# Per-key-block completion counts for the attention weighted sums, and an even spread of the dense matmul pieces over the positions of a step

A Trainium2 kernel in raw Bass, reviewed for correctness before it was run.

## The reference

~~~python
import numpy as np
import jax
import jax.numpy as jnp
def _softmax(x, axis=-1):
    return jax.nn.softmax(x, axis=axis)
def _gelu(x):
    return jax.nn.gelu(x, approximate=True)
def _silu(x):
    return jax.nn.silu(x)
def _sigmoid(x):
    return jax.nn.sigmoid(x)
def _layernorm(x, axis=-1, eps=1e-05):
    m = jnp.mean(x, axis=axis, keepdims=True)
    v = jnp.var(x, axis=axis, keepdims=True)
    return (x - m) / jnp.sqrt(v + eps)
def _scatter_add(tgt, idx, src, axis=0):
    return tgt.at[idx].add(src)
def _segment_sum(src, seg, n):
    return jax.ops.segment_sum(src, seg, n)
kernel_name = 'mk_seq_preln_d1_jaxref_r8_35d602'
def setup_inputs(seed: int=0):
    np.random.seed(seed)
    _w = jnp.asarray
    def _L0_attn_setup():
        import jax, jax.numpy as jnp
        import numpy as np
        import math
        B, L, D, H = (32, 64, 512, 32)
        HD = D // H
        key = jax.random.key(seed)
        ks = jax.random.split(key, 9)
        s = 1.0 / math.sqrt(D)
        return {'x': jax.random.normal(ks[0], (B, L, D), jnp.float32), 'Wq': jax.random.normal(ks[1], (D, D), jnp.float32) * s, 'bq': jax.random.normal(ks[2], (D,), jnp.float32) * s, 'Wk': jax.random.normal(ks[3], (D, D), jnp.float32) * s, 'bk': jax.random.normal(ks[4], (D,), jnp.float32) * s, 'Wv': jax.random.normal(ks[5], (D, D), jnp.float32) * s, 'bv': jax.random.normal(ks[6], (D,), jnp.float32) * s, 'Wo': jax.random.normal(ks[7], (D, D), jnp.float32) * s, 'bo': jax.random.normal(ks[8], (D,), jnp.float32) * s}
    _L0_attn_in = _L0_attn_setup()
    def _L0_ffn_setup():
        import jax, jax.numpy as jnp
        import numpy as np
        EPS = 1e-05
        def _bitlinear(x, w):
            scale = jnp.mean(jnp.abs(w))
            q = jnp.round(jnp.clip(w / (scale + EPS), -1.0, 1.0))
            deq = q * scale
            return x @ deq.T
        key = jax.random.key(seed)
        k1, k2, k3, k4 = jax.random.split(key, 4)
        B, S, H, I = (4, 256, 512, 1376)
        return {'hidden_states': jax.random.normal(k1, (B, S, H), dtype=jnp.float32), 'w_gate': jax.random.normal(k2, (I, H), dtype=jnp.float32) * 0.02, 'w_up': jax.random.normal(k3, (I, H), dtype=jnp.float32) * 0.02, 'w_down': jax.random.normal(k4, (H, I), dtype=jnp.float32) * 0.02}
    _L0_ffn_in = _L0_ffn_setup()
    _d = {'L0_attn_x': _L0_attn_in['x'], 'L0_attn_Wq': _L0_attn_in['Wq'], 'L0_attn_bq': _L0_attn_in['bq'], 'L0_attn_Wk': _L0_attn_in['Wk'], 'L0_attn_bk': _L0_attn_in['bk'], 'L0_attn_Wv': _L0_attn_in['Wv'], 'L0_attn_bv': _L0_attn_in['bv'], 'L0_attn_Wo': _L0_attn_in['Wo'], 'L0_attn_bo': _L0_attn_in['bo'], 'L0_ffn_w_gate': _L0_ffn_in['w_gate'], 'L0_ffn_w_up': _L0_ffn_in['w_up'], 'L0_ffn_w_down': _L0_ffn_in['w_down']}
    _x0 = _d['L0_attn_x']
    _d['L0_attn_x'] = jax.random.normal(jax.random.fold_in(jax.random.key(seed), 1), (4, 512, 512), dtype=_x0.dtype)
    del _x0
    return _d
def reference(L0_attn_x, L0_attn_Wq, L0_attn_bq, L0_attn_Wk, L0_attn_bk, L0_attn_Wv, L0_attn_bv, L0_attn_Wo, L0_attn_bo, L0_ffn_w_gate, L0_ffn_w_up, L0_ffn_w_down):
    def _L0_attn_ref(x, Wq, bq, Wk, bk, Wv, bv, Wo, bo):
        import jax, jax.numpy as jnp
        import numpy as np
        import math
        B, L, D, H = (32, 64, 512, 32)
        HD = D // H
        b, l, d = x.shape
        h, hd = (H, HD)
        q = (x @ Wq.T + bq).reshape(b, l, h, hd).transpose(0, 2, 1, 3)
        k = (x @ Wk.T + bk).reshape(b, l, h, hd).transpose(0, 2, 1, 3)
        v = (x @ Wv.T + bv).reshape(b, l, h, hd).transpose(0, 2, 1, 3)
        scores = jnp.einsum('bhqd,bhkd->bhqk', q, k) / math.sqrt(hd)
        causal = jnp.tril(jnp.ones((l, l), bool))
        scores = jnp.where(causal, scores, -jnp.inf)
        att = jax.nn.softmax(scores, axis=-1)
        out = jnp.einsum('bhqk,bhkd->bhqd', att, v)
        out = out.transpose(0, 2, 1, 3).reshape(b, l, d)
        return out @ Wo.T + bo
    def _L0_ffn_ref(hidden_states, w_gate, w_up, w_down):
        import jax, jax.numpy as jnp
        import numpy as np
        EPS = 1e-05
        def _bitlinear(x, w):
            scale = jnp.mean(jnp.abs(w))
            q = jnp.round(jnp.clip(w / (scale + EPS), -1.0, 1.0))
            deq = q * scale
            return x @ deq.T
        gate = _bitlinear(hidden_states, w_gate)
        up = _bitlinear(hidden_states, w_up)
        inter = gate * up
        out = _bitlinear(inter, w_down)
        return out
    x = L0_attn_x
    x = x + _L0_attn_ref(_layernorm(x, axis=-1), L0_attn_Wq, L0_attn_bq, L0_attn_Wk, L0_attn_bk, L0_attn_Wv, L0_attn_bv, L0_attn_Wo, L0_attn_bo)
    x = x + _L0_ffn_ref(_layernorm(x, axis=-1), L0_ffn_w_gate, L0_ffn_w_up, L0_ffn_w_down)
    return x
_drawn_inputs = setup_inputs
def setup_inputs(seed=0):
    import zlib
    import numpy as np
    out = dict(_drawn_inputs(seed))
    spreads = {}
    factors = {'L0_attn_bq': 8.0, 'L0_attn_bk': 8.0}
    for name, (base, spread) in spreads.items():
        noise = np.random.default_rng([zlib.crc32(name.encode()), seed]).standard_normal(out[name].shape)
        drawn = base * np.exp(spread * noise) if base else spread * noise
        out[name] = jnp.asarray(drawn.astype(out[name].dtype))
    for name, factor in factors.items():
        out[name] = (out[name] * factor).astype(out[name].dtype)
    return out
~~~

## The kernel before

This version passed the check below.

Parts that the change does not touch are left out, as marked.

~~~python
import concourse.bass as bass
from concourse import mybir
from contextlib import ExitStack
F32 = mybir.dt.float32
F32R = mybir.dt.float32r
F16 = mybir.dt.float16
BF16 = mybir.dt.bfloat16
ALU = mybir.AluOpType
ACT = mybir.ActivationFunctionType
AX = mybir.AxisListType
P = 128
B, L, D = 4, 512, 512
H = 32
HD = D // H
I = 1376
NT = L // P
NC = D // P
NI = -(-I // P)
IR = I - (NI - 1) * P
HALF = L // 2
BLOCKS = D // P
QH = 4
QUADS = H // QH
SLOTS = 2
EPS = 1e-5
X2_SCALE = 64.0
INTER_SCALE = 2.0 ** -15
OUT_SCALE = 1.0 / (X2_SCALE * X2_SCALE * INTER_SCALE)
NEG = -1e30
MROW = 96
SEG = {0: (0, 0), 1: (512, 128), 3: (896, 384), 2: (1024, 256)}
PW = 1280
FILLS = 3 * QH
MAXES = 4 * QH
MAX_BANK, DENSE_BANK, SCORE_BANK, SUM_BANK = 0, 2, 4, 6
POS = 20
FILL_AT = {n: n for n in range(FILLS)}
MAX_AT = {n + 3: n for n in range(FILLS)}
M_AT, SUM_AT = 16, 17
EVEN_AT = 0
JOIN_AT = {1: ("den",), 2: ("num", "move"), 4: (0,), 6: (1,), 8: (2,), 10: (3,)}
JOIN = ("den", "num", "move", 0, 1, 2, 3)
DIVIDE_AT = 12
STEPS = [
    [("qk", 2), ("x2", 0), ("x2", 1), ("qk", 3), ("gu", 0), ("gu", 1)],
    [("gu", n) for n in range(2, 8)],
    [("qk", 4), ("qk", 5)] + [("gu", n) for n in range(8, 10)],
    [("gu", 10), ("x2", 2), ("x2", 3), ("dn", 0), ("dn", 1)],
    [("qk", 6), ("qk", 7)] + [("gu", n) for n in range(11, 12)],
    [("gu", n) for n in range(12, 17)],
    [("gu", n) for n in range(17, 22)],
    [("dn", 2), ("dn", 3)],
]
PIECES = {"xT": 1, "v": NC, "wo": NC, "qk": NC, "x2": 1, "gu": NC, "dn": NI}
FFN_KINDS = ("wo", "x2", "gu", "dn")
BEFORE = [("xT", n) for n in range(NC)] + [("qk", 0), ("qk", 1)] + [("v", n) for n in range(NT)]
def has(kind, attn, ffn):
    return ffn if kind in FFN_KINDS else attn
def dense_order(attn, ffn):
    order = BEFORE + [("wo", n) for n in range(NT)] + sum(STEPS, [])
    return [u for u in order if has(u[0], attn, ffn)]
def placed(t, attn, ffn):
    pieces = [(u, c) for u in STEPS[t] if has(u[0], attn, ffn) for c in range(PIECES[u[0]])]
    at = [[] for _ in range(POS)]
    for n, piece in enumerate(pieces):
        at[n * POS // max(len(pieces), POS)].append(piece)
    return at
def finished(t, attn, ffn, lag=0):
    at = [[] for _ in range(QUADS * POS)]
    for step in range(QUADS):
        for pos, pieces in enumerate(placed(step, attn, ffn)):
            at[min(step * POS + pos + lag, len(at) - 1)] += [u for u, c in pieces if c == PIECES[u[0]] - 1]
    return at[t * POS:t * POS + POS]
def start(attn, ffn):
    pieces = [(u, c) for u in BEFORE[-NT:] + [("wo", n) for n in range(NT)] if has(u[0], attn, ffn) for c in range(NC)]
    every = 2 if ffn else 1
    seq, fills = [], 0
    for n, (u, c) in enumerate(pieces):
        seq.append((u[0], u[1], c))
        if attn and n >= NC and (n - NC) % every == every - 1 and fills < FILLS:
            seq.append(("max", fills, 0))
            fills += 1
            if fills == FILLS:
                at = len(seq) + 1
    if attn:
        seq.insert(at, ("m", 0, 0))
    return seq
RAW = ([(0, c, 1, P, I) for c in range(NC)] + [(1, c, 1, P, I) for c in range(NC)]
       + [(2, c, 2, P, D) for c in range(0, NI - 1, 2)] + [(2, NI - 1, 1, IR, D)])
RAW_RING = 3
SUMS = {-1: range(0, 2), 0: range(2, 6), 1: range(6, 10), 2: range(10, 14)}
SUM_AT_POS = (3, 8, 13, 18)
TERNARY = {3: range(0, 2), 4: range(2, 5), 5: range(5, 8), 6: range(8, 11), 7: range(11, 14)}
POOL_TERNARY_AT, DVE_TERNARY_AT = (2, 8, 13), (8, 13, 18)
THR_AT = max(SUMS)
def raw_at(table, places, t, pos):
    return [n for n, at in zip(table.get(t, ()), places) if at == pos]
def preln_block(nc, x, wq, bq, wk, bk, wv, bv, wo, bo, wg, wu, wd, out):
    ctx = ExitStack()
    with ctx:
        def sb(name, shape, dt, where=ctx):
            return where.enter_context(nc.sbuf_tensor(name, shape, dt))
        def sem(name):
            return ctx.enter_context(nc.semaphore(name))
        wq_sb = sb("wq_sb", [P, NC, D], F32)
        wk_sb = sb("wk_sb", [P, NC, D], F32)
        wv_sb = sb("wv_sb", [P, NC, D], F32)
        wo_sb = sb("wo_sb", [P, NC, D], F32)
        tg = sb("tg", [P, NC, I], F16)
        tu = sb("tu", [P, NC, I], F16)
        td = sb("td", [P, NI, D], F16)
        bq_sb = sb("bq_sb", [P, BLOCKS], F32)
        bk_sb = sb("bk_sb", [P, BLOCKS], F32)
        bv_sb = sb("bv_sb", [P, D], F32)
        bo_sb = sb("bo_sb", [P, D], F32)
        ident = sb("ident", [P, P], F32)
        ident_b = sb("ident_b", [P, P], BF16)
        future = sb("future", [P, P], BF16)
        ones = sb("ones", [P, P], F32)
        is_even = sb("is_even", [P, 1], F32)
        is_odd = sb("is_odd", [P, 1], F32)
        minus_half = sb("minus_half", [P, NT], F32)
        absum = sb("absum", [P, len(RAW)], F32)
        wscale = sb("wscale", [P, 3], F32)
        wthr = sb("wthr", [P, 3], F32)
        wnthr = sb("wnthr", [P, 3], F32)
        fscale = sb("fscale", [P, 2], F32)
        xa = sb("xa", [P, NT, D], F32)
        xr = sb("xr", [P, NT, D], F32)
        stats = sb("stats", [P, NT, 6], F32)
        mv = sb("mv", [P, NT, 2], F32)
        rstd = sb("rstd", [P, NT, 1], F32)
        xT = sb("xT", [P, NC, L], F32)
        v_aug = sb("v_aug", [P, NT, H // 2, 64], F32)
        qstk = [sb(f"qstk{s}", [P, QH, L], F32R) for s in range(SLOTS)]
        kstk = [sb(f"kstk{s}", [P, QH, L], F32R) for s in range(SLOTS)]
        qk_hi = [sb(f"{n}_hi", [P, L], F32R) for n in "qk"]
        qk_lo = [sb(f"{n}_lo", [P, L], F32R) for n in "qk"]
        mx = [sb(f"mx{s}", [P, NT, QH], F32) for s in range(2)]
        mneg = sb("mneg", [QH, L], F32R)
        probs = sb("probs", [P, QH, PW], F32)
# ... lines 142 to 153 left out
        ps = ctx.enter_context(nc.psum_tensor("ps", [P, 8, 512], F32))
# ... lines 155 to 191 left out
        probs_masked = sem("probs_masked")
        sums_done = sem("sums_done")
        even_parts = sem("even_parts")
        parts_joined = sem("parts_joined")
# ... lines 196 to 223 left out
        def load_raw(eng, n):
            m, c, k, rows, cols = RAW[n % len(RAW)]
            wait(eng, raw_summed, min(n - RAW_RING + 1, len(RAW)))
            wait(eng, ternary, n - RAW_RING + 1 - len(RAW))
            src = (wg, wu, wd)[m]
            src = src[P * c:P * (c + k - 1) + rows, :].rearrange("(k p) n -> p k n", p=rows)
# ... lines 230 to 233 left out
        def _(sp):
# ... lines 235 to 241 left out
            def stack(j, t):
                s, blk, e = t % SLOTS, t // 2, t % 2
                wait(sp, lo_ready, j * 2 * BLOCKS + 2 * blk + 2, sp_alone)
                wait(sp, scores_ready, (j * QUADS + t - SLOTS + 1) * FILLS)
                for n, (qs, ks) in enumerate(((qk_hi[0], qk_hi[1]), (qk_lo[0], qk_hi[1]), (qk_hi[0], qk_lo[1]), (qk_lo[0], qk_lo[1]))):
                    for stk, part in ((qstk, qs), (kstk, ks)):
                        sp.dma_start(stk[s][HD * n:HD * n + HD, :, :].bitcast(F32),
                                     part[64 * e:64 * e + 64, :].bitcast(F32)).then_inc(stack_ready[s], 16)
            def iteration(j, attn, ffn):
                first = isinstance(j, int) and attn
                if attn:
# ... lines 253 to 257 left out
                for t in range(QUADS):
                    if attn and t + 2 < QUADS:
                        stack(j, t + 2)
                    if first and t == 2:
                        sp.dma_start(xr[:], x_v[0]).then_inc(xr_loaded, 16)
                        sp.dma_start(wo_sb[:], wo.rearrange("(c p) n -> p c n", p=P)).then_inc(wo_loaded, 16)
                    for n in TERNARY.get(t, ()) if first else ():
                        if n + RAW_RING < len(RAW):
                            load_raw(sp, len(RAW) + n + RAW_RING)
                    if attn and t == 4:
                        if ffn:
                            wait(sp, x2_ps, (j - 1) * NT + NT, sp_alone)
                            sp.dma_start(xa[:], x_v[(j + 1) % B]).then_inc(xa_loaded, 16)
                        else:
                            wait(sp, xT_ps, NC)
                            sp.dma_start(xa[:], x_v[1]).then_inc(xa_loaded, 16)
                if ffn:
                    wait(sp, y_ready, j * NT + 2, sp_alone)
                    sp.dma_start(out_v[j - 1], xr[:]).then_inc(stored, 16)
# ... lines 277 to 284 left out
        def _(g):
# ... lines 286 to 328 left out
            g.wait_ge(bias_loaded, 64)
            def mask(j, t, n):
                h, f = divmod(n, 3)
                wait(g, exp_done, (j * QUADS + t) * FILLS + n + 1, pool_alone)
                at = SEG[(0, 1, 3)[f]][0]
                k = (1, 1, 2)[f]
                v = probs[:, h, at:at + k * P].rearrange("p (a q) -> p a q", a=k)
                pool.affine_select(out=v, in_=v, compare_op=ALU.is_ge, fill=0.0, base=0,
                                   pattern=[[0, k], [1, P]], channel_multiplier=-1).then_inc(probs_masked, 1)
            def divide(j, blk):
                if blk == 0:
                    wait(g, wo_ps, j * NT)
                for tt in range(NT):
                    wait(g, rden_ready, (j * BLOCKS + blk) * NT + tt + 1)
                    part = slice(P * tt, P * tt + P)
                    pool.tensor_tensor(aT[:, blk, part], num[:, part], den[:, part], ALU.mult).then_inc(aT_ready, 1)
            def parts(i, n):
                half, ch = divmod(n, NI)
                m = P if ch < NI - 1 else IR
                wait(g, inter_ready, i * 2 * NI + n + 1)
                g.sem_inc(pool_alone, 1)
                pool.tensor_copy(ih[0:m, ch, :], inter[n % 2][0:m, :]).then_inc(ih_ready, 1)
                wait(g, ih_ready, i * 2 * NI + n + 1)
                pool.tensor_tensor(il[0:m, ch, :], inter[n % 2][0:m, :], ih[0:m, ch, :], ALU.subtract).then_inc(il_ready, 1)
            def iteration(j, attn, ffn):
                first = isinstance(j, int) and attn
                if ffn:
                    divide(j - 1, BLOCKS - 1)
                    wait(g, xr_loaded, 16 * j)
                    for tt in range(NT):
                        pool.tensor_tensor(xr[:, tt, :], xr[:, tt, :], bo_sb[:], ALU.add).then_inc(xbo_ready, 1)
                    rsqrt(2 * j + 1, X2_SCALE)
                for t in range(QUADS):
                    done = finished(t, attn, ffn, 2)
                    for pos in range(POS):
                        if attn and pos in FILL_AT:
                            mask(j, t, FILL_AT[pos])
                        for kind, n in done[pos]:
                            if kind == "gu":
                                parts(j - 1, n)
                        if attn and pos == DIVIDE_AT and t % 2 == 0 and t:
                            divide(j, t // 2 - 1)
                        for n in raw_at(TERNARY, POOL_TERNARY_AT, t, pos) if first else ():
                            m, c, k, rows, cols = RAW[n]
                            l = n + len(RAW)
                            wait(g, raw_loaded[l % RAW_RING], 16 * (l // RAW_RING + 1))
                            wait(g, thr_step, THR_STEPS)
                            pool.tensor_scalar((tg, tu, td)[m][0:rows, c:c + k, :],
                                               raw[l % RAW_RING][0:rows, 0:k * cols].rearrange("p (k n) -> p k n", k=k),
                                               wnthr[0:rows, m:m + 1], None, ALU.is_lt).then_inc(negatives, 1)
                    if attn and t == 6:
                        rsqrt(2 * j + 2, 1.0)
            iteration(0, True, False)
            with g.Fori(1, B) as j:
                iteration(j, True, True)
            iteration(B, False, True)
        @block.scalar
        def _(a):
            act = nc.scalar
            def high_part(j, n):
                blk, k = divmod(n, 2)
                wait(a, qk_ps, j * 2 * BLOCKS + n + 1)
                for s in range(SLOTS):
                    wait(a, stack_ready[s], 128 * (j * QUADS // SLOTS + blk))
                act.activation(qk_hi[k][:], ps[:, dense_bank["qk", n], :], ACT.Identity,
                               bias=(bq_sb, bk_sb)[k][:, blk:blk + 1]).then_inc(hi_ready, 1)
            def max_row(j, t):
                wait(a, m_ps, j * QUADS + t + 1)
                wait(a, mrow_ready, 16 * (j * QUADS + t))
                act.activation(mneg[:], ps[0:QH, m_bank(t), :], ACT.Copy, scale=-1.0).then_inc(mneg_ready, 1)
                wait(a, mneg_ready, j * QUADS + t + 1)
                a.dma_start(qstk[t % SLOTS][MROW:MROW + 1, :, :].bitcast(F32), mneg[:].bitcast(F32)).then_inc(mrow_ready, 16)
            def exps(j, t, n):
                h, f = divmod(n, 3)
                wait(a, scores_ready, (j * QUADS + t) * FILLS + n + 1)
                if n == 0:
                    wait(a, sums_done, j * QUADS + t)
                lo, hi = ((0, 512), (0, 384), (128, 512))[f]
                at = SEG[(0, 1, 3)[f]][0]
                act.activation(probs[:, h, at:at + hi - lo], ps[:, SCORE_BANK + n % 2, lo:hi], ACT.Exp,
                               scale=HD ** -0.5).then_inc(exp_done, 1)
            def even_heads(j, blk):
                wait(a, sums_done, j * QUADS + 2 * blk + 2)
                wait(a, aT_ready, (j * BLOCKS + blk) * NT)
                act.activation(num[:], ps[:, SUM_BANK, :], ACT.Copy, scale=is_even[:]).then_inc(even_parts, 1)
                act.activation(den[:], ps[:, SUM_BANK, :], ACT.Copy, scale=is_odd[:]).then_inc(even_parts, 1)
            def gate(i, n):
                m = P if n % NI < NI - 1 else IR
                wait(a, gu_ps, i * 2 * NI + n + 1)
                if n >= 2:
                    wait(a, inter_ready, i * 2 * NI + n - 1)
                act.activation(gate_s[n % 2][0:m, :], ps[0:m, dense_bank["gu", n], 0:HALF], ACT.Copy,
                               scale=INTER_SCALE).then_inc(gate_ready, 1)
            def magnitudes(n):
                m, c, k, rows, cols = RAW[n]
                a.wait_ge(raw_loaded[n % RAW_RING], 16 * (n // RAW_RING + 1))
                act.activation((tg, tu, td)[m][0:rows, c:c + k, :],
                               raw[n % RAW_RING][0:rows, 0:k * cols].rearrange("p (k n) -> p k n", k=k),
                               ACT.Abs, accum_out=absum[0:rows, n:n + 1]).then_inc(raw_summed, 1)
                load_raw(a, n + RAW_RING)
            def x2_high(i, n):
                wait(a, x2_ps, i * NT + n + 1)
                c = 2 * (n % 2)
                act.activation(x2h[:, c:c + 2, :], ps[:, dense_bank["x2", n], :].rearrange("p (c t) -> p c t", c=2),
                               ACT.Copy).then_inc(x2h_ready, 1)
            def iteration(j, attn, ffn):
                first = isinstance(j, int) and attn
                if attn:
                    for c in (0, 1):
                        wait(a, xT_ps, j * NC + c + 1)
                        act.activation(xT[:, c, :], ps[:, dense_bank["xT", c], :], ACT.Copy).then_inc(xT_act, 1)
                    high_part(j, 0)
                    high_part(j, 1)
                if first:
                    a.wait_ge(const_ready, CONSTS)
                if ffn:
                    even_heads(j - 1, BLOCKS - 1)
                if attn:
                    max_row(j, 0)
                for n in SUMS[-1] if first else ():
                    magnitudes(n)
                for t in range(QUADS):
                    done = finished(t, attn, ffn)
                    for pos in range(POS):
                        if attn and pos in FILL_AT:
                            exps(j, t, FILL_AT[pos])
                        for kind, n in done[pos]:
                            if kind == "qk":
                                high_part(j, n)
                            elif kind == "x2":
                                x2_high(j - 1, n)
                            elif kind == "gu":
                                gate(j - 1, n)
                        if attn and pos == EVEN_AT and t % 2 == 0 and t:
                            even_heads(j, t // 2 - 1)
                        if attn and pos == M_AT and t + 1 < QUADS:
                            max_row(j, t + 1)
                        for n in raw_at(SUMS, SUM_AT_POS, t, pos) if first else ():
                            magnitudes(n)
            a.wait_ge(bias_loaded, 64)
            dense_bank = banks(True, False)
            iteration(0, True, False)
            dense_bank = banks(True, True)
            with a.Fori(1, B) as j:
                iteration(j, True, True)
            dense_bank = banks(False, True)
            iteration(B, False, True)
        @block.vector
        def _(v):
            dve = nc.vector
            def moments(count):
                for tt in range(NT):
                    wait(v, stats_ready, (count - 1) * NT + tt + 1, dve_alone)
                    dve.bn_aggr(mv[:, tt, :], stats[:, tt, :]).then_inc(mv_ready, 1)
            def normalise(count, src, dst, ready):
                wait(v, rstd_ready, count)
                for tt in range(NT):
                    dve.tensor_scalar(dst[:, tt, :], src[:, tt, :], mv[:, tt, 0:1], rstd[:, tt, :],
                                      ALU.subtract, ALU.mult).then_inc(ready, 1)
            def low_part(j, n):
                blk, k = divmod(n, 2)
                wait(v, hi_ready, j * 2 * BLOCKS + n + 1)
                dve.scalar_tensor_tensor(out=qk_lo[k][:], in0=ps[:, dense_bank["qk", n], :],
                                         scalar=(bq_sb, bk_sb)[k][:, blk:blk + 1], in1=qk_hi[k][:].bitcast(F32),
                                         op0=ALU.add, op1=ALU.subtract).then_inc(lo_ready, 1)
            def maxima(j, t, n):
                h, u = divmod(n, 3)
                wait(v, max_ps, (j * QUADS + t) * FILLS + n + 1)
                for i, lo, hi in (((3, 0, 512),), ((2, 0, 384),), ((1, 0, 256), (0, 256, 384)))[u]:
                    dve.reduce_max(mx[t % 2][:, i, h:h + 1], ps[:, max_bank(t, n), lo:hi], AX.X).then_inc(max_ready, 1)
            def join(j, blk, pieces):
                for what in pieces:
                    if what == "den":
                        wait(v, even_parts, j * 2 * BLOCKS + 2 * blk + 2)
                        dve.scalar_tensor_tensor(out=den[:], in0=ps[:, SUM_BANK + 1, :], scalar=is_even[:], in1=den[:],
                                                 op0=ALU.mult, op1=ALU.add).then_inc(parts_joined, 1)
# ... lines 505 to 507 left out
                    elif what == "move":
                        wait(v, parts_joined, j * 2 * BLOCKS + 2 * blk + 2, dve_alone)
                        dve.stream_shuffle(den[:], den[:], [(i + HD) % 32 for i in range(32)]).then_inc(den_moved, 1)
                    else:
                        if what == 0:
                            wait(v, den_moved, j * BLOCKS + blk + 1)
                        part = den[:, P * what:P * what + P]
                        dve.reciprocal(part, part).then_inc(rden_ready, 1)
# ... lines 516 to 528 left out
            def product(i, n):
                m = P if n % NI < NI - 1 else IR
                wait(v, gate_ready, i * 2 * NI + n + 1)
                if n >= 2:
# ... lines 533 to 564 left out
            def make_ternary(n):
                m, c, k, rows, cols = RAW[n]
                l = n + len(RAW)
                t = (tg, tu, td)[m][0:rows, c:c + k, :]
                v.wait_ge(negatives, n + 1)
                dve.scalar_tensor_tensor(out=t, in0=raw[l % RAW_RING][0:rows, 0:k * cols].rearrange("p (k n) -> p k n", k=k),
                                         scalar=wthr[0:rows, m:m + 1], in1=t, op0=ALU.is_gt, op1=ALU.subtract).then_inc(ternary, 1)
            def iteration(j, attn, ffn):
                first = isinstance(j, int) and attn
                if attn:
# ... lines 575 to 579 left out
                if first:
                    v.wait_ge(const_ready, CONSTS)
                if ffn:
                    join(j - 1, BLOCKS - 1, JOIN)
                for kind, n, c in start(attn, ffn):
                    if kind == "max":
                        maxima(j, 0, n)
                    elif kind == "v" and c == NC - 1:
                        values(j, n)
                    elif kind == "wo" and c == NC - 1:
                        residual(j - 1, n)
                if ffn:
                    moments(2 * j + 1)
                    normalise(2 * j + 1, xr, xa, xn2_ready)
                for t in range(QUADS):
                    done = finished(t, attn, ffn, 1)
                    if first and t == THR_AT + 1:
                        thresholds()
                    if attn and t == QUADS - 1:
                        normalise(2 * j + 2, xa, xa, xn_ready)
                    for pos in range(POS):
                        if attn and pos in MAX_AT and t + 1 < QUADS:
                            maxima(j, t + 1, MAX_AT[pos])
# ... lines 603 to 611 left out
                        if attn and pos in JOIN_AT and t % 2 == 0 and t:
                            join(j, t // 2 - 1, JOIN_AT[pos])
                        for n in raw_at(TERNARY, DVE_TERNARY_AT, t, pos) if first else ():
                            make_ternary(n)
                    if attn and t == 5:
# ... lines 617 to 636 left out
        def _(pe):
            mm = nc.tensor.matmul
            def read_by(j, u):
                kind, n = u
                i = j - 1
                return {
                    "xT": lambda: (xT_act, j * 2 + n + 1) if n < 2 else (xT_dve, j * 2 + n - 1),
                    "qk": lambda: (lo_ready, j * 2 * BLOCKS + n + 1),
                    "v": lambda: (v_ready, j * 2 * NT + 2 * n + 2),
# ... lines 646 to 650 left out
            def dense(j, u, c):
                kind, n = u
                bank = dense_bank[u]
                at = order.index(u)
                if c == 0:
                    if at >= 2:
                        wait(pe, *read_by(j, order[at - 2]))
                    else:
                        wait(pe, y_ready, (j - 1) * NT + at + 1)
                if kind == "xT":
                    if n == 0:
# ... lines 662 to 665 left out
                elif kind == "qk":
                    blk, k = divmod(n, 2)
                    if n == 0 and c == 0:
                        wait(pe, xT_act, 2 * j + 2)
                        wait(pe, xT_dve, 2 * j + 2)
                    i = mm(ps[:, bank, :], (wq_sb, wk_sb)[k][:, c, P * blk:P * blk + P], xT[:, c, :],
                           start=(c == 0), stop=(c == NC - 1))
                    if c == NC - 1:
# ... lines 674 to 680 left out
                        wait(pe, aT_ready, (j * BLOCKS - 1) * NT + n + 1)
                    i = mm(ps[:, bank, :], aT[:, c, P * n:P * n + P], wo_sb[:, c, :], start=(c == 0), stop=(c == NC - 1))
                    if c == NC - 1:
                        i.then_inc(wo_ps, 1)
                elif kind == "x2":
                    half, cc = divmod(n, 2)
                    if n == 0:
                        wait(pe, xn2_ready, j * NT)
                    for k in range(2):
                        for tt in range(2):
                            i = nc.tensor.transpose(ps[:, bank, HALF * k + P * tt:HALF * k + P * tt + P],
                                                    xa[:, 2 * half + tt, P * (2 * cc + k):P * (2 * cc + k) + P], ident[:])
                    i.then_inc(x2_ps, 1)
                elif kind == "gu":
                    half, ch = divmod(n, NI)
                    m = P if ch < NI - 1 else IR
                    if ch == 0 and c == 0:
                        wait(pe, x2l_ready, (j - 1) * NT + 2 * half + 2)
                    k, c0 = divmod(c, 2)
                    for cc in (2 * c0, 2 * c0 + 1):
                        for part in (x2h, x2l):
                            i = mm(ps[0:m, bank, HALF * k:HALF * k + HALF], (tg, tu)[k][:, cc, P * ch:P * ch + m],
                                   part[:, cc, :], start=(cc == 0 and part is x2h), stop=(cc == NC - 1 and part is x2l))
                    if c == NC - 1:
                        i.then_inc(gu_ps, 1)
                else:
                    half, tt = divmod(n, 2)
                    m = P if c < NI - 1 else IR
                    wait(pe, il_ready, (j - 1) * 2 * NI + NI * half + c + 1)
                    for part in (ih, il):
                        i = mm(ps[:, bank, :], part[0:m, c, P * tt:P * tt + P], td[0:m, c, :],
                               start=(c == 0 and part is ih), stop=(c == NI - 1 and part is il))
                    if c == NI - 1:
                        i.then_inc(dn_ps, 1)
            def max_fill(j, t, n):
                h, u = divmod(n, 3)
                s = t % SLOTS
                if n == 0:
                    wait(pe, stack_ready[s], 128 * (j * QUADS // SLOTS + t // SLOTS + 1))
                    wait(pe, max_ready, (j * QUADS + t) * MAXES)
                    wait(pe, mneg_ready, j * QUADS + t)
                elif n >= 2:
                    wait(pe, max_ready, (j * QUADS + t) * MAXES + READS[n - 2])
                for qb, at, k in (((3, 0, 512),), ((2, 0, 384),), ((1, 0, 256), (0, 256, 256)))[u]:
                    mm(ps[:, max_bank(t, n), at:at + k], qstk[s][0:MROW, h, P * qb:P * qb + P], kstk[s][0:MROW, h, 0:k],
                       start=True, stop=False)
                    i = mm(ps[:, max_bank(t, n), at + P * qb:at + P * qb + P], ident_b[:], future[:], start=False, stop=True)
                i.then_inc(max_ps, 1)
            def max_rows(j, t):
                wait(pe, max_ready, (j * QUADS + t + 1) * MAXES)
                for qb in range(NT):
                    i = nc.tensor.transpose(ps[0:QH, m_bank(t), P * qb:P * qb + P], mx[t % 2][:, qb, :], ident[:])
                i.then_inc(m_ps, 1)
            def fill(j, t, n):
                h, f = divmod(n, 3)
                wait(pe, exp_done, (j * QUADS + t) * FILLS + n - 1)
                s = t % SLOTS
                if n == 0:
                    wait(pe, mrow_ready, 16 * (j * QUADS + t + 1))
                q, k = qstk[s][0:MROW + 1, h, :], kstk[s][0:MROW + 1, h, :]
                for kb, q0, at in (((0, 0, 0),), ((1, 128, 0),), ((3, 256, 0), (2, 256, 256)))[f]:
                    i = mm(ps[:, SCORE_BANK + n % 2, at:at + L - q0], k[:, P * kb:P * kb + P], q[:, q0:L], start=True, stop=True)
                i.then_inc(scores_ready, 1)
            def weighted_sums(j, t):
                blk, e = divmod(t, 2)
                wait(pe, probs_masked, (j * QUADS + t + 1) * FILLS)
                if t == 0:
                    wait(pe, v_ready, (j + 1) * 2 * NT)
                if e == 0:
                    wait(pe, parts_joined, (j * BLOCKS + blk) * 2)
                for n, kb in enumerate((0, 1, 3, 2)):
                    at, q0 = SEG[kb]
                    for h in range(QH):
                        i = mm(ps[32 * h:32 * h + 32, SUM_BANK + e, q0:L], v_aug[:, kb, QH * blk + h, 32 * e:32 * e + 32],
                               probs[:, h, at:at + L - q0], start=(n == 0), stop=(n == NT - 1))
                i.then_inc(sums_done, 1)
            def iteration(j, attn, ffn):
                first = isinstance(j, int) and attn
                for u in BEFORE[:-NT] if attn else ():
                    for c in range(PIECES[u[0]]):
                        dense(j, u, c)
                if first:
                    pe.wait_ge(wv_loaded, 16)
                for kind, n, c in start(attn, ffn):
                    if kind == "max":
                        if first and n == 0:
                            pe.wait_ge(const_ready, CONSTS)
                        max_fill(j, 0, n)
                    elif kind == "m":
                        max_rows(j, 0)
                    else:
                        dense(j, (kind, n), c)
                if first:
                    pe.wait_ge(wqk_loaded, 32)
                for t in range(QUADS):
                    pieces = placed(t, attn, ffn)
                    for pos in range(POS):
                        if attn and pos in FILL_AT:
                            fill(j, t, FILL_AT[pos])
                        if attn and pos in MAX_AT and t + 1 < QUADS:
                            max_fill(j, t + 1, MAX_AT[pos])
                        for u, c in pieces[pos]:
                            dense(j, u, c)
                        if attn and pos == M_AT and t + 1 < QUADS:
                            max_rows(j, t + 1)
                        if attn and pos == SUM_AT:
                            weighted_sums(j, t)
                    if first and t == THR_AT:
                        pe.wait_ge(raw_summed, len(RAW))
                        pe.wait_ge(max_ready, (t + 2) * MAXES)
                        pe.wait_ge(mneg_ready, t + 2)
                        mm(ps[:, MAX_BANK + 1, 0:len(RAW)], ones[:], absum[:], start=True, stop=True).then_inc(sums_ready, 1)
                        pe.wait_ge(thr_step, 3)
                if first:
                    pe.wait_ge(wo_loaded, 16)
                    pe.wait_ge(ternary, len(RAW))
            pe.wait_ge(const_ready, IDENT_STEPS)
            pe.wait_ge(wqk0_loaded, 32)
            dense_bank, order = banks(True, False), dense_order(True, False)
            iteration(0, True, False)
            dense_bank, order = banks(True, True), dense_order(True, True)
            with pe.Fori(1, B) as j:
                iteration(j, True, True)
            dense_bank, order = banks(False, True), dense_order(False, True)
            iteration(B, False, True)
def banks(attn, ffn):
    return {u: DENSE_BANK + n % 2 for n, u in enumerate(dense_order(attn, ffn))}
def max_bank(t, n):
    return MAX_BANK + (t * (FILLS + 1) + n) % 2
def m_bank(t):
    return max_bank(t, FILLS)
READS = [sum(2 if k % 3 == 2 else 1 for k in range(n + 1)) for n in range(FILLS)]
THR_STEPS = 8
IDENT_STEPS = 3
CONSTS = 1 + 8 + 2 * (P // 32) + 1 + 3 * SLOTS + 1
_INS = ["x", "wq", "bq", "wk", "bk", "wv", "bv", "wo", "bo", "wg", "wu", "wd"]
def kernel(L0_attn_x, L0_attn_Wq, L0_attn_bq, L0_attn_Wk, L0_attn_bk, L0_attn_Wv, L0_attn_bv, L0_attn_Wo, L0_attn_bo,
           L0_ffn_w_gate, L0_ffn_w_up, L0_ffn_w_down):
    import numpy as np
    import concourse.bacc as bacc
    from concourse.bass_utils import run_bass_kernel_spmd
    def rows(w):
        w = np.asarray(w)
        r = w.reshape((BLOCKS, QH, 2, HD) + w.shape[1:])
        return np.ascontiguousarray(np.moveaxis(r, (2, 3, 1), (1, 2, 3)).reshape(w.shape))
    t = lambda w: np.ascontiguousarray(np.asarray(w).T)
    arrays = {
        "x": np.asarray(L0_attn_x), "wq": t(rows(L0_attn_Wq)), "bq": t(rows(L0_attn_bq).reshape(BLOCKS, P)), "wk": t(rows(L0_attn_Wk)),
        "bk": t(rows(L0_attn_bk).reshape(BLOCKS, P)), "wv": t(L0_attn_Wv), "bv": np.asarray(L0_attn_bv), "wo": t(L0_attn_Wo),
        "bo": np.asarray(L0_attn_bo), "wg": t(L0_ffn_w_gate), "wu": t(L0_ffn_w_up), "wd": t(L0_ffn_w_down),
    }
    nc = bacc.Bacc("TRN2", target_bir_lowering=False, num_devices=1)
    aps = [nc.dram_tensor(f"in_{n}", arrays[n].shape, mybir.dt.from_np(arrays[n].dtype), kind="ExternalInput").ap() for n in _INS]
    out = nc.dram_tensor("out", (B, L, D), F32, kind="ExternalOutput").ap()
# ... lines 835 to 838 left out
~~~

## The change

The weighted sums on the tensor engine now signal after each of the four key blocks instead of once per quad. The exps of the next quad then wait only for the key blocks whose part of `probs` they overwrite. In iterations that carry the FFN, the dense pieces of a step are spread evenly over all 20 positions even when there are fewer than 20, so that they fill gaps between score fills more evenly. The other engines take their positions from the same `placed` table through `finished`.

~~~diff
--- before.py
+++ after.py
@@ -62,9 +62,9 @@
 def placed(t, attn, ffn):
     pieces = [(u, c) for u in STEPS[t] if has(u[0], attn, ffn) for c in range(PIECES[u[0]])]
     at = [[] for _ in range(POS)]
     for n, piece in enumerate(pieces):
-        at[n * POS // max(len(pieces), POS)].append(piece)
+        at[n * POS // (len(pieces) if ffn else POS)].append(piece)
     return at
 def finished(t, attn, ffn, lag=0):
     at = [[] for _ in range(QUADS * POS)]
     for step in range(QUADS):
@@ -400,16 +400,16 @@
                 a.dma_start(qstk[t % SLOTS][MROW:MROW + 1, :, :].bitcast(F32), mneg[:].bitcast(F32)).then_inc(mrow_ready, 16)
             def exps(j, t, n):
                 h, f = divmod(n, 3)
                 wait(a, scores_ready, (j * QUADS + t) * FILLS + n + 1)
-                if n == 0:
-                    wait(a, sums_done, j * QUADS + t)
+                if n < 3:
+                    wait(a, sums_done, (j * QUADS + t - 1) * NT + (1, 2, 4)[n])
                 lo, hi = ((0, 512), (0, 384), (128, 512))[f]
                 at = SEG[(0, 1, 3)[f]][0]
                 act.activation(probs[:, h, at:at + hi - lo], ps[:, SCORE_BANK + n % 2, lo:hi], ACT.Exp,
                                scale=HD ** -0.5).then_inc(exp_done, 1)
             def even_heads(j, blk):
-                wait(a, sums_done, j * QUADS + 2 * blk + 2)
+                wait(a, sums_done, (j * QUADS + 2 * blk + 2) * NT)
                 wait(a, aT_ready, (j * BLOCKS + blk) * NT)
                 act.activation(num[:], ps[:, SUM_BANK, :], ACT.Copy, scale=is_even[:]).then_inc(even_parts, 1)
                 act.activation(den[:], ps[:, SUM_BANK, :], ACT.Copy, scale=is_odd[:]).then_inc(even_parts, 1)
             def gate(i, n):
@@ -752,9 +752,9 @@
                     at, q0 = SEG[kb]
                     for h in range(QH):
                         i = mm(ps[32 * h:32 * h + 32, SUM_BANK + e, q0:L], v_aug[:, kb, QH * blk + h, 32 * e:32 * e + 32],
                                probs[:, h, at:at + L - q0], start=(n == 0), stop=(n == NT - 1))
-                i.then_inc(sums_done, 1)
+                    i.then_inc(sums_done, 1)
             def iteration(j, attn, ffn):
                 first = isinstance(j, int) and attn
                 for u in BEFORE[:-NT] if attn else ():
                     for c in range(PIECES[u[0]]):
~~~

## The check

The check is the build for the chip, then a run in the instruction-level simulator with its race detector on. The run must end, and the outputs must be finite and agree with the reference within bounds. The ways it can end:

A. it passes
B. a data race: two accesses to the same memory (SBUF, PSUM or DRAM) that nothing orders, a PSUM bank conflict among them
C. a semaphore race: a wait that different increments can meet, or an increment or clear that is not ordered with a wait and can change what the wait sees
D. deadlock or hang: instructions wait on each other for ever, whether the build finds the cycle, the simulator stops, or the run times out
E. NaN or inf turns up in an output or on the way
F. wrong values: finite, but they differ from the reference by more than the check allows
G. a read of memory that was never written or still holds another tile's data, or an access out of bounds
H. the build refuses the kernel: no space, an operand or instruction that the hardware rules do not allow, or a check of the builder such as low-precision accumulation
I. the chip stops the program with an error

## The review, before the run

**`sums_done` counts.** `i.then_inc(sums_done, 1)` now stands inside `for n, kb`, so each quad gives 4 increments, in the order kb 0, 1, 3, 2. An iteration gives 32 and the kernel 128. Only the tensor engine increments it, in program order, so each count has one meaning.

- `even_heads` waits for `(j * QUADS + 2 * blk + 2) * NT`. That covers both quads of the block in full before ScalarE reads `SUM_BANK`. For the last block, called with `j - 1`, it is 32j, exactly what has been issued.
- `join` on VectorE reads `SUM_BANK + 1` behind `even_parts`, so it inherits this wait.
- The visible code has no other wait on `sums_done`.

**`probs` reuse.** Columns 0:512 hold kb 0, 512:896 hold kb 1, and 896:1280 hold kb 3 then kb 2. Exp n=0 overwrites kb 0 and waits for 1. n=1 overwrites kb 1 and waits for 2. n=2 overwrites kb 3 and kb 2 and waits for 4.

- Each increment follows all four heads' matmuls, so exps with n >= 3 are covered by the waits of n < 3, since ScalarE is in order.
- `scores_ready` of `fill(t, 0)` also follows `weighted_sums(t-1)` on the tensor engine.
- Pool's masks of t-1 finished before those sums, by `wait(pe, probs_masked, ...)`. The masks of t follow `exp_done`.

**Edge values.** At j=0, t=0 the waits are -3, -2 and 0. The `wait` helper already gets negative values, for example in `load_raw` and in `fill` with n=0. At j=1, t=0 they are 29, 30 and 32, against 32 issued by iteration 0. The new waits are never stricter than the old one for the last quad, so they add no cycle.

**`placed`.** With `ffn`, `n * POS // len(pieces)` stays below 20 and no step is empty. Without `ffn` there are at most 8 pieces, placed at n as before. Only steps 0 (18 pieces), 2 (16) and 4 (12) move in the joint iteration. Unit order is unchanged, so `dense_order`, `banks` and the `order[at - 2]` waits still match.

**Deadlock after the move.** This is the least trusted place, since all queues are in order.

- Step 0: qk3 ends at position 10, gu0 at 14, gu1 at 18. gu1 starts at 15 and needs `lo_ready` of qk3, made by VectorE at 11. gu3 starts in step 1 at 3 and needs product 1, at step 0 position 19.
- Pool's `parts` for gu1 slips to step 1 position 0, behind `mask(j,1,0)`. That mask needs exp and fill 0 of step 1, neither of which needs `parts`. Product 3, at position 6, comes later.
- Step 2: qk4 ends at 3, qk5 at 8, gu8 at 13, gu9 at 18. `parts(9)` runs at step 3 position 0. dn0's piece c=9 is at position 10.
- Step 4: qk6 ends at 5, qk7 at 11, gu11 at 18. `low_part(7)` runs at 12. SP's `stack(j, 6)` also needs step 4's last fill, at 11. The first user, `max_fill(j, 6, 0)`, is at step 5 position 3.
- gu12 and gu13 wait for qk7 (step 4, position 12) and gu11 (step 4, position 19), both earlier.
- In the FFN-only iteration there are no fills, so only the unchanged unit order counts.

**Buffers whose users moved.**

- `qk_hi` and `qk_lo` are guarded by `stack_ready` and `lo_ready`.
- `gate_s` is guarded by `inter_ready`. `ih`/`il` are rewritten only after later gu matmuls, which follow the dn reads on the tensor engine. `x2h` is likewise rewritten behind `x2_ps`.
- `inter` reuse lies in omitted, unchanged lines of `product`, and the unit order behind it is the same.
- Each dense PSUM bank is freed by its last reader before unit n+2 starts.

**PSUM accumulation.** The `start` flags and the order of matmuls within each group are unchanged. Weighted sums, scores, maxima and dense groups use separate banks, so a gu group left open across `weighted_sums` is harmless.

**Numerics and layout.** No operand, shape or dtype changes.

A 92%, B 2%, C 1%, D 3%, E 0.3%, F 1%, G 0.2%, H 0.4%, I 0.1%.

Forecast: A

## The result

The version passed the check.

## Which parts matter

Each of these was run through the same check:

- the change without its part at lines 404 to 405 (from `if n == 0:`) of the kernel before: passed the check
- the change without its part at lines 411 to 411 (from `wait(a, sums_done, j * QUADS + 2 * blk + 2)`) of the kernel before: passed the check
- the change without its part at lines 756 to 756 (from `i.then_inc(sums_done, 1)`) of the kernel before: deadlocked ("DeadlockException: Deadlock detected! / simulate(): machine quiescent with 20 timeline(s) still parked — deadlock: /   core 0 I-1823: parked on SemWait { wait: SyncWait { sync_type: semaphore, id: 144, ant_name: Some("sums_done"), wait_mode: sem_ge_imm, wait_value: Some(2), wait_reg: None }, receive_overhead_ns: 8 }")

## Why

**The new waits need the moved increment, and a run shows it.** With `i.then_inc(sums_done, 1)` left outside the key-block loop, each quad gives one increment. The parked wait has value 2. The formula `(j * QUADS + t - 1) * NT + (1, 2, 4)[n]` gives 2 only for j=0, t=1, n=1, and `even_heads` asks for at least 8.

In code order, the tensor engine issues `weighted_sums(0, 0)` at position 17 of step 0, which brings the count to 1. Step 1's fills come next, and `weighted_sums(0, 1)` stands at position 17 of step 1. ScalarE stands at `exps(0, 1, 1)` and waits for 2. The next increment is in `weighted_sums(0, 1)`, which waits for `probs_masked` 24 and so for 24 exps. Before that, `fill(0, 1, 3)` waits for `exp_done` 14, and ScalarE has given 13. ScalarE therefore waits for the tensor engine, and the tensor engine for ScalarE. With the increment inside the loop, quad 0 gives 4 and the wait is met.

**Reuse of `probs`.** The new waits are right: kb order 0, 1, 3, 2 and `SEG` make exp 0 need one block, exp 1 two, and exp 2 all four. They are not the only thing that keeps the accesses in order, though. The run with the old `wait(a, sums_done, j * QUADS + t)` passed. For quad number g = 8j + t that wait asks for g, while 4g increments precede it, so it holds almost nothing.

What holds in that run is `wait(a, scores_ready, (j * QUADS + t) * FILLS + n + 1)`. The tensor engine issues `fill(t, 0)` after `weighted_sums(t-1)`, and the Trainium skill, "TensorE: Matmul & The Clock Gate", says matmuls complete in program order. The first score of a quad thus implies the earlier sums are done. A fill moved ahead of the previous sums would make the new waits necessary (not run).

**Reads of the sum banks.** The run with `even_heads` still waiting for `j * QUADS + 2 * blk + 2` passed too. For blocks 0 to 2, `exps(j, 2 * blk + 2, 0)` precedes `even_heads` on ScalarE, and its score follows both quads' sums. For the last block in iterations 1 to 3, `high_part(j, 0)` and `high_part(j, 1)` come first and wait for matmuls issued after the last sums.

In the last iteration neither stands in front. The even bank is still safe, because `exps(3, 7, 0)` already followed quad 6's sums. The odd bank, read by `join`, is less clear under the weak wait. The likely cover is VectorE's handling of dn 3 at the end of step 7, whose last matmuls follow the sums at position 17, but those VectorE lines are left out. In the version under review the value (8j + 2·blk + 2)·4 covers both banks without this.

**Placement.** `n * POS // len(pieces)` is at most 19. The tensor engine, ScalarE, VectorE and Pool all take positions from `placed`, and unit order is unchanged. In step 0 of a joint iteration, qk3 ends at 10 and gu1 starts at 15. Its bank needs qk3's `lo_ready`, due at VectorE position 11. Pool's `parts` for gu1 moves to step 1 position 0, where the mask ahead of it does not need it. A spread that put a producer behind its consumer in an in-order queue would deadlock (not run).

**Not settled.** No run leaves out the `placed` part alone, and none restores both old waits together. The evidence shows no timing, and because of the `scores_ready` order the finer waits release no exp early.

## On a chip

The pass leaves open how the chip takes the denser increments, 32 per attention iteration instead of 8. The Trainium skill, "VectorE: DVE Perf Modes", tells of a trn2 bug in which high-rate semaphore increments from one engine can deadlock another, and nothing shown says whether this rate comes near it. Whether the change saves time on a chip rests on nothing shown.

## The review in hindsight

The forecast was right. The count "each quad gives 4 increments" against waits of 1, 2 and 4 holds, and the run without the moved increment confirms that the new waits hang when fewer increments are given.

There is one omission, which did not affect the forecast. The review offered the `sums_done` waits as the guard of `probs`, and added that "`scores_ready` of `fill(t, 0)` also follows `weighted_sums(t-1)`", without concluding that this makes the new waits redundant. The same order mostly protects `even_heads`, which the review credited to its wait alone. The loop body of the tensor engine's `iteration`, with `fill` at position 0 and `weighted_sums` at 17, showed this before any run, and two runs with the old waits passed.

The placement numbers it named as least trusted agree with the pass, but no separate run tested them.

## What to carry to other kernels

When a change alters how many increments one trip gives, recompute every wait on that semaphore. Waits that are too high can hang, as the run without the moved increment did; waits that are too low may pass unnoticed when another ordering covers them, as two runs did here. Before crediting a wait with safety, look for a second order, such as a later matmul on the same in-order engine that the reader already waits for. Such redundancy depends on issue order, so check it again whenever work is moved.
